# A change to a kernel

A Trainium2 kernel in raw Bass. Each change is traced through the code before it is run; then its result is given, and at the end why.

## The inputs

From the reference program:

~~~python
kernel_name = 'mk_macaron_d1_jaxref_r4_98a085'
_drawn_inputs = setup_inputs
def setup_inputs(seed: int=0):
    np.random.seed(seed)
    _w = jnp.asarray
    def _L0_attn_setup():
        import jax, jax.numpy as jnp
        import numpy as np
        B, T = (4, 512)
        D_MODEL = 256
        N_HEADS = 8
        HEAD_DIM = 64
        KV_LRANK = 64
        def _orthogonalize_per_head(w):
            chunks = w.reshape(N_HEADS, HEAD_DIM, D_MODEL)
            def ns(m):
                A = m @ m.T
                Bm = 1.5 * jnp.eye(HEAD_DIM, dtype=m.dtype) - 0.5 * A
                return Bm @ m
            return jax.vmap(ns)(chunks).reshape(w.shape)
        key = jax.random.key(seed)
        ks = jax.random.split(key, 6)
        def lin(k, out_dim, in_dim):
            bound = 1.0 / np.sqrt(in_dim)
            return jax.random.uniform(k, (out_dim, in_dim), jnp.float32, -bound, bound)
        Wq = _orthogonalize_per_head(lin(ks[0], N_HEADS * HEAD_DIM, D_MODEL))
        return {'x': jax.random.normal(ks[1], (B, T, D_MODEL), jnp.float32), 'Wq': Wq, 'Wkv_down': lin(ks[2], KV_LRANK, D_MODEL), 'Wk_up': lin(ks[3], N_HEADS * HEAD_DIM, KV_LRANK), 'Wv_up': lin(ks[4], N_HEADS * HEAD_DIM, KV_LRANK), 'Wo': lin(ks[5], D_MODEL, N_HEADS * HEAD_DIM)}
    _L0_attn_in = _L0_attn_setup()
    def _L0_ffn_setup():
        import jax, jax.numpy as jnp
        import numpy as np
        B, S, H, I, E = (2, 1024, 256, 128, 8)
        key = jax.random.key(seed)
        ks = jax.random.split(key, 5)
        scale_h = 1.0 / np.sqrt(H)
        scale_i = 1.0 / np.sqrt(I)
        return {'hidden_states': jax.random.normal(ks[0], (B, S, H), dtype=jnp.float32), 'gate_w': jax.random.normal(ks[1], (E, H), dtype=jnp.float32) * scale_h, 'w_gate': jax.random.normal(ks[2], (E, I, H), dtype=jnp.float32) * scale_h, 'w_up': jax.random.normal(ks[3], (E, I, H), dtype=jnp.float32) * scale_h, 'w_down': jax.random.normal(ks[4], (E, H, I), dtype=jnp.float32) * scale_i}
    _L0_ffn_in = _L0_ffn_setup()
    _d = {'L0_attn_x': _L0_attn_in['x'], 'L0_attn_Wq': _L0_attn_in['Wq'], 'L0_attn_Wkv_down': _L0_attn_in['Wkv_down'], 'L0_attn_Wk_up': _L0_attn_in['Wk_up'], 'L0_attn_Wv_up': _L0_attn_in['Wv_up'], 'L0_attn_Wo': _L0_attn_in['Wo'], 'L0_ffn_gate_w': _L0_ffn_in['gate_w'], 'L0_ffn_w_gate': _L0_ffn_in['w_gate'], 'L0_ffn_w_up': _L0_ffn_in['w_up'], 'L0_ffn_w_down': _L0_ffn_in['w_down']}
    _x0 = _d['L0_attn_x']
    _d['L0_attn_x'] = jax.random.normal(jax.random.fold_in(jax.random.key(seed), 1), (4, 1024, 256), dtype=_x0.dtype)
    del _x0
    return _d
def setup_inputs(seed=0):
    import zlib
    import numpy as np
    out = dict(_drawn_inputs(seed))
    spreads = {}
    factors = {'L0_attn_Wq': 3.989,
     'L0_attn_Wkv_down': 4.05,
     'L0_attn_Wk_up': 3.821,
     'L0_attn_Wv_up': 3.5,
     'L0_attn_Wo': 3.448}
    for name, (base, spread) in spreads.items():
        noise = np.random.default_rng([zlib.crc32(name.encode()), seed]).standard_normal(out[name].shape)
        drawn = base * np.exp(spread * noise) if base else spread * noise
        out[name] = jnp.asarray(drawn.astype(out[name].dtype))
    for name, factor in factors.items():
        out[name] = (out[name] * factor).astype(out[name].dtype)
    return out
~~~

## The kernel

This version passes the check below. Parts that the changes do not touch are left out, as marked.

~~~python
from contextlib import ExitStack
import concourse.bass as bass
from concourse import mybir
from concourse.alu_op_type import AluOpType as ALU
ACT = mybir.ActivationFunctionType
F32 = mybir.dt.float32
BF16 = mybir.dt.bfloat16
F32R = mybir.dt.float32r
I32 = mybir.dt.int32
AX_X = mybir.AxisListType.X
ds = bass.ds
P = 128
D = 256
DC = D // P
BATCH = 4
SEQ = 1024
TOK = BATCH * SEQ
NT = TOK // P
HEADS = 8
HD = 64
PAIRS = HEADS // 2
EXPERTS = 8
INNER = 128
SLOT_TILES = NT + EXPERTS
SLOTS = SLOT_TILES * P
EPS = 1e-5
SCALE = HD ** -0.5
HALF = 512
QT = SEQ // P
KT = SEQ // P
STEPS = 2 * KT
# ... lines 32 to 45 stand in the diff
def build(nc, x_in, gate_t, w_gu, w_dn, w_q, w_k, w_v, w_o_t, w_kvd, out):
    with ExitStack() as ctx:
        def sb(name, shape, dt=F32):
            return ctx.enter_context(nc.sbuf_tensor(name, shape, dt))
        sems = {}
        def sem(name):
# ... lines 52 to 59 stand in the diff
        keys_next = sb("keys_next", [P, 2, SEQ], F32R)
        keys_now = sb("keys_now", [P, 2, SEQ], F32R)
        latent_next = sb("latent_next", [P, KT, HD])
# ... lines 63 to 69 stand in the diff
        before = sb("before", [P, P])
        ones = sb("ones", [P, P])
# ... lines 72 to 74 left out
        st = sb("st", [P, 8, NT])
        slots = sb("slots", [P, NT], I32)
        slot_row = sb("slot_row", [P, NT], I32)
# ... lines 78 to 85 stand in the diff
        tile_experts = sb("tile_experts", [P, SLOT_TILES // RING + 1], I32)
        logits = sb("logits", [P, NT * EXPERTS])
# ... lines 88 to 93 left out
        xn_t = arena_a[:, :].rearrange("p (c n) -> p c n", c=DC)
        gu_sb = arena_a[:, 0:4096].rearrange("p (e c n) -> p e c n", e=EXPERTS, c=DC)
# ... lines 96 to 102 stand in the diff
            return arena_a[:, 6144 + n * 256:6144 + (n + 1) * 256].rearrange("p (t e) -> p t e", e=EXPERTS)
# ... lines 104 to 107 left out
        def take(n, w):
            a = take_at[0]
# ... lines 110 to 119 stand in the diff
        rows_t = take(2, D)
        hid_t = take(2, INNER)
        assert take_at[0] <= 8192
        ps = [ctx.enter_context(nc.psum_tensor(f"ps{i}", [P, 2, HALF], F32)) for i in range(3)]
        ps_o = ctx.enter_context(nc.psum_tensor("ps_o", [P, HALF], F32))
        ps_x = ctx.enter_context(nc.psum_tensor("ps_x", [P, HALF], F32))
        banks = [ps[i][:, j, :] for i in range(3) for j in range(2)] + [ps_o[:, :], ps_x[:, :]]
        ps_s = ps[0:2]
# ... lines 128 to 134 stand in the diff
            body(0, True)
            with eng.Fori(1, n) as i:
                body(i, False)
        block = ctx.enter_context(nc.Block())
        def pe_transposed(pe, tag):
            def logit(i, k):
                n = 2 * i + k
                pe.wait_ge(sem(f"col_ready_{tag}"), n + 1)
                for j in range(2):
                    for c in range(DC):
                        last = nc.tensor.matmul(banks[2][:, ds((2 * n + j) * EXPERTS, EXPERTS)],
                                                x_col[:, k, j * D + c * P:j * D + (c + 1) * P], gate_w[:, c, :],
                                                start=(c == 0), stop=(c == DC - 1))
                last.then_inc(sem(f"logit_{tag}"), 1)
            start = EARLY if tag == "f2" else 0
            def body(i, first):
                for k in range(2):
                    n = 2 * i + k
                    pe.wait_ge(sem(f"row_ready_{tag}"), 2 * n + 2)
                    if not first:
                        pe.wait_ge(sem(f"col_ready_{tag}"), n - 1)
                    for j in range(2):
                        for c in range(DC):
                            last = nc.tensor.transpose(banks[k][:, j * D + c * P:j * D + (c + 1) * P],
                                                       x_row[:, k, j * D + c * P:j * D + (c + 1) * P], ident[:, :])
                    last.then_inc(sem(f"row_turned_{tag}"), 1)
                    if k == 1:
                        logit(i, 0)
                    elif not first and not (isinstance(i, int) and 2 * i == start):
                        logit(i - 1, 1)
# ... lines 165 to 171 left out
            def body(i, first, between=None):
                for k in range(2):
                    n = 2 * i + k
                    if k == 1 and between:
                        between()
                    act.wait_ge(sem(f"row_turned_{tag}"), n + 1)
                    if not first:
                        act.wait_ge(sem(f"logit_{tag}"), n - 1)
                    nc.scalar.activation(x_col[:, k, :], banks[k], ACT.Copy).then_inc(sem(f"col_ready_{tag}"), 1)
# ... lines 181 to 191 left out
            def body(i, first):
                for k in range(2):
                    for j in range(2):
                        t = 4 * i + 2 * k + j
                        if not first and j == 0:
                            dve.wait_ge(sem(f"row_turned_{tag}"), 2 * i + k - 1)
                        nc.vector.tensor_scalar(x_row[:, k, j * D:(j + 1) * D], x_tile(t), st[:, 4, ds(t, 1)],
                                                st[:, 5, ds(t, 1)], ALU.mult, ALU.add) \
                            .then_inc(sem(f"row_ready_{tag}"), 1)
            if tag == "f1":
                def arrived(g):
                    dve.wait_ge(sem(f"x_loaded{g}"), 16)
                    with dve.Fori(g * NT // LOADS, (g + 1) * NT // LOADS) as t:
                        tile_stats(t, tag)
# ... lines 206 to 218 left out
        def link(ins):
            link_count[0] += 1
            ins.then_inc(sem("dve_link"), 1)
            nc.vector.wait_ge(sem("dve_link"), link_count[0])
        def tile_stats(t, tag):
            nc.vector.bn_stats(stats[:, ds(t, 1), :], x_tile(t)).then_inc(sem(f"stats_{tag}"), 1)
        def dve_stats(dve, tag, t0, t1, part=0):
# ... lines 226 to 249 left out
        def act_std(act, tag, t0=0, t1=NT, part=0):
            act.wait_ge(sem(f"var_{tag}"), part + 1)
            nc.scalar.activation(st[:, 3, t0:t1], st[:, 1, t0:t1], ACT.Sqrt).then_inc(sem(f"std_{tag}"), 1)
        def dve_route(dve, tag):
# ... lines 254 to 263 left out
            nc.vector.tensor_copy(st[:, 7, :], top).then_inc(sem(f"top_{tag}"), 1)
# ... lines 265 to 267 left out
            link(nc.vector.tensor_tensor(one_hot, rank, top.unsqueeze(2).to_broadcast(wide), ALU.is_equal))
            nc.vector.tensor_copy(route_tmp(0), one_hot).then_inc(sem(f"one_hot_{tag}"), 1)
# ... lines 270 to 277 stand in the diff
            link(nc.vector.tensor_copy(a, counts))
# ... lines 279 to 284 left out
            n, up, end, base, tmp = (small[:, j, :] for j in range(5))
# ... lines 286 to 305 left out
            at_row, lo = st[:, 1, :], st[:, 2, :]
            link(nc.vector.tensor_scalar(slot_row[:, :], slots[:, :], 7, 7, ALU.logical_shift_right,
# ... lines 308 to 314 stand in the diff
            for g in range(RING):
                ts = slice(g * NT // RING, (g + 1) * NT // RING)
                lows = [P, NT // RING, P]
                nc.vector.tensor_tensor(hot_lo[:, ts, :], lo[:, ts].unsqueeze(2).to_broadcast(lows),
                                        count_p[:, :].unsqueeze(1).to_broadcast(lows), ALU.is_equal) \
# ... lines 320 to 336 stand in the diff
            padded = arena_a[:, 6144 + 1450:6144 + 1450 + SLOT_TILES + RING + LAG]
            cnt = padded[:, LAG:LAG + SLOT_TILES]
# ... lines 339 to 351 left out
        def pe_tokens(pe, tag):
            pe.wait_ge(sem(f"hot_id_{tag}"), 2)
# ... lines 354 to 366 stand in the diff
            hot = route_tmp(0).rearrange("p t e -> p (t e)")
# ... lines 368 to 370 left out
                .then_inc(sem(f"ranks_{tag}"), 1)
# ... lines 372 to 433 stand in the diff
                    last = nc.tensor.transpose(banks[k % 2][:, c * P:(c + 1) * P], rows_in[:, k, c * P:(c + 1) * P],
                                               ident[:, :])
                last.then_inc(sem(f"in_turned_{tag}"), 1)
            digits, ready = [], []
# ... lines 438 to 440 left out
            def gate_up(t, k, e):
                pe.wait_ge(sem(f"rows_{tag}"), t + 1)
                if old(t, 2):
                    pe.wait_ge(sem(f"hid_{tag}"), t - 1)
                for c in range(DC):
                    last = nc.tensor.matmul(banks[2 + k % 2][:, 0:2 * INNER], rows_t[:, k % 2, c * P:(c + 1) * P],
                                            gu_rows[:, ds(e * (DC * 2 * INNER) + c * 2 * INNER, 2 * INNER)],
                                            start=(c == 0), stop=(c == DC - 1))
                last.then_inc(sem(f"gate_up_{tag}"), 1)
            def turn_hidden(t, k):
                pe.wait_ge(sem(f"hid_{tag}"), t + 1)
                if old(t, 2):
                    pe.wait_ge(sem(f"hid_t_{tag}"), t - 1)
                nc.tensor.transpose(banks[4 + k % 2][:, 0:P], hid[:, k % 2, :], ident[:, :]) \
                    .then_inc(sem(f"hid_turned_{tag}"), 1)
            def down(t, k, e):
                pe.wait_ge(sem(f"hid_t_{tag}"), t + 1)
                if old(t, 2):
                    pe.wait_ge(sem(f"y_ready_{tag}"), t - 1)
# ... lines 460 to 565 stand in the diff
                                        start=(d == 0), stop=(d == DC - 1))
            last.then_inc(sem("q_made"), 1)
        def act_queries(act, slot, c, n, bank):
            act.wait_ge(sem("q_made"), n + 1)
            nc.scalar.activation(q_hi[:, slot, c * HALF:(c + 1) * HALF], bank, ACT.Copy).then_inc(sem("q_hi"), 1)
# ... lines 571 to 696 left out
        STEP_B = PAIRS * STEPS
        SUM_B = PAIRS * 2 * (KT - 1)
        NORM_B = PAIRS * 2 - 1 + QUARTERS
        def pe_attention(pe):
# ... lines 701 to 717 left out
            pe.wait_ge(sem("q_fill"), 4)
            def batch(b):
# ... lines 720 to 751 left out
                    last.then_inc(sem("valued"), 1)
# ... lines 753 to 858 left out
                def project(t):
                    if t >= 2:
                        pe.wait_ge(sem("att_added"), QT * b + t - 1)
                    else:
                        pe.wait_ge(sem("max_taken"), MAXES * PAIRS * b + MAXES * (PAIRS + (not last_batch)))
# ... lines 864 to 867 left out
                    last.then_inc(sem("projected"), 1)
# ... lines 869 to 876 left out
                pe.wait_ge(sem("att_added"), QT * b + QT)
            with pe.Fori(0, BATCH - 1) as b:
                batch(b)
# ... lines 880 to 885 stand in the diff
                act_latents(act, 0, j, banks[4 + j])
# ... lines 887 to 891 left out
            def batch(b):
# ... lines 893 to 897 left out
                def exps(p, s):
                    c, kt = s // KT, s % KT
                    n = p * STEPS + s
                    act.wait_ge(sem("scored"), STEP_B * b + n + 1)
# ... lines 902 to 911 left out
                            act.wait_ge(sem("valued"), STEP_B * b + used_val + 1)
# ... lines 913 to 915 left out
                    act.wait_ge(sem("valued"), STEP_B * b + p * STEPS + (c + 1) * KT)
# ... lines 917 to 959 left out
                            act_early_rows(act, following)
# ... lines 961 to 967 stand in the diff
                        after_values(p, d)
# ... lines 969 to 974 left out
            with act.Fori(0, BATCH - 1) as b:
# ... lines 976 to 992 stand in the diff
                dve_queries(dve, n // 2, n % 2, n, banks[n])
            queries(0)
            queries(1)
            for m in range(MAXES):
                dve_max(dve, m, m)
                if m in (3, 6):
# ... lines 999 to 1006 stand in the diff
                def max_next(p):
# ... lines 1008 to 1017 left out
                def normalize(p, c, first, n):
                    dve.wait_ge(sem("o_copied"), 2 * PAIRS * b + 2 * p + c + 1)
                    o = att_o[:, p, c * HALF + first:c * HALF + first + n]
                    nc.vector.tensor_tensor(o, o, denom[:, c, first:first + n], ALU.mult).then_inc(sem("normed"), 1)
# ... lines 1022 to 1061 left out
                    nc.vector.tensor_tensor(x, x, ps_m[t % 2][:, 0:D], ALU.add).then_inc(sem("att_added"), 1)
                    dve.wait_ge(sem("att_added"), QT * b + t + 1)
                    tile_stats(b * QT + t, "f2")
# ... lines 1065 to 1074 left out
            dve.wait_ge(sem("att_added"), NT)
        def pool_attention(pool):
            def batch(b):
                for p in range(PAIRS):
                    for c in range(2):
                        for kt in range(1, KT):
                            n = p * STEPS + c * KT + kt
                            k = 2 * p + c
                            pool.wait_ge(sem("exp_done"), STEP_B * b + n + 1)
                            if kt == 1:
                                pool.wait_ge(sem("valued"), STEP_B * b + n)
# ... lines 1086 to 1090 left out
            with pool.Fori(0, BATCH - 1) as b:
# ... lines 1092 to 1097 stand in the diff
            sp.wait_ge(sem("lat_rows"), 2)
            batch()
            sp.wait_ge(sem("q_fill"), 4)
# ... lines 1101 to 1107 left out
            with sp.Fori(0, BATCH - 1) as b:
# ... lines 1109 to 1115 stand in the diff
        @block.sync
        def _(sp):
            for g in range(LOADS):
                n = NT // LOADS
                sp.dma_start(x_res[:, g * n * D:(g + 1) * n * D].rearrange("p (t d) -> p t d", d=D),
# ... lines 1121 to 1135 stand in the diff
                pool.affine_select(out=base, in_=base, pattern=[[-1, P]], compare_op=compare, fill=fill,
                                   base=0, channel_multiplier=1).then_inc(sem(name), 1)
            pool.memset(ones[:, :], 1.0).then_inc(sem("filled"), 1)
            pool.memset(ident[:, :], 0.0).then_inc(sem("filled"), 1)
            pool.memset(before[:, :], 0.0).then_inc(sem("filled"), 1)
            pool.wait_ge(sem("filled"), 3)
            mask(ident, ALU.not_equal, "masks", 1.0, ident[:, :])
# ... lines 1143 to 1171 stand in the diff
            for half in range(2):
                act.dma_start(kvd[:, :, half * HD:(half + 1) * HD], w_kvd).then_inc(sem("consts_loaded"), 16)
            for dst, src in ((q_raw, w_q), (k_raw, w_k), (v_raw, w_v), (o_raw, w_o_t)):
                act.dma_start(dst, src).then_inc(sem("raw_loaded"), 16)
# ... lines 1176 to 1182 stand in the diff
                    act.wait_ge(sem("folded"), 4 * p + 2 * a + 1)
# ... lines 1184 to 1190 left out
            act_attention(act)
# ... lines 1192 to 1198 stand in the diff
            pe.wait_ge(sem("consts_loaded"), 48)
# ... lines 1200 to 1206 stand in the diff
            for p in range(PAIRS):
                for a in range(2):
# ... lines 1209 to 1211 left out
                    for c in range(DC):
                        last = nc.tensor.matmul(banks[5 + a][:, 256 * c:256 * c + HD], q_raw[h, p, c * P:(c + 1) * P],
                                                k_raw[h, p, :], start=True, stop=True)
                    last.then_inc(sem("folded"), 1)
# ... lines 1216 to 1218 left out
            pe_attention(pe)
# ... lines 1220 to 1225 stand in the diff
           L0_ffn_gate_w, L0_ffn_w_gate, L0_ffn_w_up, L0_ffn_w_down):
# ... lines 1227 to 1251 left out
~~~

## The check

Each version is built for the chip and then run in the instruction-level simulator with its race detector on. The run must end, and the outputs must be finite and agree with the reference within bounds. A version can fail by a data race, a semaphore race, a deadlock, NaN or inf, wrong values, a read of memory that it has not written, or a refusal by the build. The simulator fills memory that was never written with NaN and refuses most reads of bytes that still belong to an earlier tile. The race detector takes semaphore waits and drains, with what follows from them, as order. Queue order serves between TensorE's matmuls and transposes, except in the row-tile case below; on another engine it does not order a compute instruction's write after an earlier compute instruction's read, whatever the distance. It also counts as data races, when nothing orders them, two engines on one PSUM bank and 32-partition quadrant, reads included; two matmuls from different row tiles of one tiling mode into one bank and quadrant; and two Pool instructions in which different Q7 cores both read or both write the same 16 partitions, the cores being counted from each operand's start partition. A wait on an engine's compute instruction covers its earlier compute instructions. Most reads of SBUF or PSUM bytes last written under another tensor's name are refused, padding included.

## Change 1, to the kernel above

~~~diff
--- before.py
+++ after.py
@@ -32,14 +32,16 @@
 BLOCKS = STEPS // 2
 MAXES = QT * 2
 LOADS = 4
+MID_LOADS = 8
 LAG = 3
 RING = 4
+HELD = 2 * RING
+PARTS = 3
 ROW_PAIRS = QT // 2
 QUERY_BLOCKS = (3, 4)
 ROUTER_BLOCKS = ((0, 7), (1, 0), (1, 7), (2, 0), (2, 3), (2, 4), (2, 7), (3, 0), (3, 3), (3, 4), (3, 6), (3, 7))
 EARLY = len(ROUTER_BLOCKS)
 MAX_PIECES = MAXES // BLOCKS
-BACK = QT + ROW_PAIRS + 2
 FOLD_O = (7, 4)
 QUARTERS = HALF // P
 PROBS = 2
@@ -52,8 +54,9 @@
             if name not in sems:
                 sems[name] = ctx.enter_context(nc.semaphore(name))
             return sems[name]
-        scaled_x = nc.dram_tensor("scaled_x", [TOK, D], F32, kind="Internal").ap()
-        sorted_y = nc.dram_tensor("sorted_y", [SLOTS, D], F32, kind="Internal").ap()
+        x_mid = nc.dram_tensor("x_mid", [TOK + P, D], F32, kind="Internal").ap()
+        x_late = nc.dram_tensor("x_late", [TOK, D], F32, kind="Internal").ap()
+        w_centred = nc.dram_tensor("w_centred", [P, EXPERTS * DC * 2 * INNER], F32, kind="Internal").ap()
         x_res = sb("x_res", [P, NT * D])
         arena_a = sb("arena_a", [P, DC * TOK])
         arena_b = sb("arena_b", [P, 8192])
@@ -63,7 +66,7 @@
         latent_now = sb("latent_now", [P, KT, HD])
         row_pairs = sb("row_pairs", [P, 2, 2 * D])
         q_split = sb("q_split", [P, PAIRS, 2, SEQ], F32R)
-        q_shift = sb("q_shift", [P, 2, 2, SEQ], F32R)
+        shift_sb = sb("shift_sb", [P, SEQ + P], F32R)
         w_qk = sb("w_qk", [P, DC, PAIRS, P])
         w_vo = sb("w_vo", [P, PAIRS, D])
         ident = sb("ident", [P, P])
@@ -78,8 +81,14 @@
         token_of = sb("token_of", [P, SLOT_TILES], I32)
         rows_store = sb("rows_store", [P, RING, 2 * D])
         hot_lo = sb("hot_lo", [P, NT, P], BF16)
-        hot_hi = sb("hot_hi", [P, NT, SLOT_TILES], BF16)
-        hot_id = sb("hot_id", [P, NT, 2, SLOT_TILES], BF16)
+        hot_id = sb("hot_id", [P, NT, 3, SLOT_TILES], BF16)
+        hot_hi = hot_id[:, :, 2, :]
+        hot_scale = sb("hot_scale", [P, NT, PARTS, SLOT_TILES], BF16)
+        scale_part = sb("scale_part", [P, PARTS, NT], BF16)
+        scale_of = sb("scale_of", [P, SLOT_TILES])
+        token_to = sb("token_to", [P, SLOT_TILES], I32)
+        centre = sb("centre", [P, 2, P])
+        spare = sb("spare", [P, 1])
         count_p = sb("count_p", [P, P])
         row0 = sb("row0", [P, SLOT_TILES])
         my_p = sb("my_p", [P, 1])
@@ -96,7 +105,7 @@
         dn_sb = arena_a[:, 4096:6144].rearrange("p (e n) -> p e n", e=EXPERTS)
         q_hi, q_lo = q_split[:, :, 0, :], q_split[:, :, 1, :]
         k_hi, k_lo = 0, 1
-        shift_row, shift_ones = q_shift[:, 0, 0, :], q_shift[:, 0, 1, 0:P]
+        shift_row, shift_ones = shift_sb[:, 0:SEQ], shift_sb[:, SEQ:SEQ + P]
         gu_rows = arena_a[:, 0:4096]
         dn_rows = arena_a[:, 4096:6144]
         def route_tmp(n):
@@ -110,10 +119,11 @@
             take_at[0] += n * w
             return arena_b[:, a:a + n * w].rearrange("p (b n) -> p b n", b=n)
         q_raw, k_raw, v_raw, o_raw = take(PAIRS, D), take(PAIRS, HD), take(PAIRS, HD), take(PAIRS, D)
-        rows_back = take(RING, D)
-        rows_in = take(RING, D)
+        rows_in = take(HELD, D)
         x_row, x_col = row_pairs, rows_store[:, 0:2, :]
         denom = rows_store[:, 2:4, :]
+        x_rows = x_in.rearrange("b t d -> (b t) d")
+        out_rows = out.rearrange("b t d -> (b t) d")
         silu_g = take(2, INNER)
         hid = take(2, INNER)
         y_rows = take(RING, D)
@@ -128,7 +138,8 @@
         ps_m = [ps[2][:, j, :] for j in range(2)]
         head_rows = [slice(a * HD, (a + 1) * HD) for a in range(2)]
         x_tiles = x_in.rearrange("b (t p) d -> p (b t) d", p=P)
-        out_tiles = out.rearrange("b (t p) d -> p (b t) d", p=P)
+        mid_tiles = x_mid[0:TOK, :].rearrange("(t p) d -> p t d", p=P)
+        late_tiles = x_late.rearrange("(t p) d -> p t d", p=P)
         def x_tile(t):
             return x_res[:, ds(t * D, D)] if not isinstance(t, int) else x_res[:, t * D:(t + 1) * D]
         def each(eng, n, body):
@@ -270,8 +281,8 @@
             dve.wait_ge(sem(f"exp_top_{tag}"), 1)
             link(nc.vector.tensor_scalar(st[:, 3, :], st[:, 3, :], 1.0, None, ALU.add))
             link(nc.vector.reciprocal(st[:, 3, :], st[:, 3, :]))
-            nc.vector.tensor_tensor(st[:, 4, :], st[:, 4, :], st[:, 3, :], ALU.mult)
-            nc.vector.tensor_tensor(st[:, 5, :], st[:, 5, :], st[:, 3, :], ALU.mult).then_inc(sem(f"scale_{tag}"), 1)
+            nc.vector.tensor_tensor(st[:, 4, :], st[:, 4, :], st[:, 3, :], ALU.mult) \
+                .then_inc(sem(f"scale_{tag}"), 1)
             dve.wait_ge(sem(f"ranks_{tag}"), 2)
             a, b = route_tmp(0), route_tmp(3)
             counts = banks[4][:, 0:NT * EXPERTS].rearrange("p (t e) -> p t e", e=EXPERTS)
@@ -308,7 +319,7 @@
                                          ALU.logical_shift_left))
             link(nc.vector.tensor_copy(at_row, slot_row[:, :]))
             highs = [P, NT, SLOT_TILES]
-            nc.vector.tensor_tensor(hot_hi[:, :, :], at_row.unsqueeze(2).to_broadcast(highs),
+            nc.vector.tensor_tensor(hot_hi, at_row.unsqueeze(2).to_broadcast(highs),
                                     row0[:, :].unsqueeze(1).to_broadcast(highs), ALU.is_equal) \
                 .then_inc(sem(f"hot_hi_{tag}"), 1)
             link(nc.vector.tensor_tensor(lo, top, at_row, ALU.subtract))
@@ -320,17 +331,35 @@
                     .then_inc(sem(f"hot_lo_{tag}"), 1)
                 if g == 0:
                     dve.wait_ge(sem(f"hot_hi_{tag}"), 1)
-                    nc.vector.tensor_tensor(hot_id[:, :, 0, :], hot_hi[:, :, :],
+                    nc.vector.tensor_tensor(hot_id[:, :, 0, :], hot_hi,
                                             count_p[:, 0:NT].unsqueeze(2).to_broadcast(highs), ALU.mult) \
                         .then_inc(sem(f"hot_id_{tag}"), 1)
+            scale, rest = st[:, 4, :], st[:, 5, :]
+            dve.wait_ge(sem(f"scale_{tag}"), 1)
+            link(nc.vector.tensor_copy(scale_part[:, 0, :], scale))
+            link(nc.vector.tensor_tensor(rest, scale, scale_part[:, 0, :], ALU.subtract))
+            link(nc.vector.tensor_copy(scale_part[:, 1, :], rest))
+            link(nc.vector.tensor_tensor(rest, rest, scale_part[:, 1, :], ALU.subtract))
+            link(nc.vector.tensor_copy(scale_part[:, 2, :], rest))
+            for j in range(PARTS):
+                nc.vector.tensor_tensor(hot_scale[:, :, j, :], hot_hi,
+                                        scale_part[:, j, :].unsqueeze(2).to_broadcast(highs), ALU.mult) \
+                    .then_inc(sem(f"hot_scale_{tag}"), 1)
             dve.wait_ge(sem(f"tokens_{tag}"), 1)
-            parts = banks[5][:, 0:2 * SLOT_TILES].rearrange("p (a h) -> p a h", a=2)
+            parts = banks[5][:, 0:3 * SLOT_TILES].rearrange("p (a h) -> p a h", a=3)
             in_tile, ids = route_tmp(0)[:, 0:5, :], route_tmp(3)[:, 0:5, :]
             in_tile, ids = (v.rearrange("p t e -> p (t e)") for v in (in_tile, ids))
             link(nc.vector.tensor_copy(in_tile, parts[:, 1, :]))
             link(nc.vector.scalar_tensor_tensor(ids, parts[:, 0, :], float(P), in_tile, ALU.mult, ALU.add))
             nc.vector.tensor_copy(token_of[:, :], ids).then_inc(sem(f"token_of_{tag}"), 1)
+            link(nc.vector.scalar_tensor_tensor(in_tile, parts[:, 2, :], spare[:, 0:1], ids, ALU.mult, ALU.add))
+            nc.vector.tensor_scalar(token_to[:, :], in_tile, spare[:, 0:1], None, ALU.subtract) \
+                .then_inc(sem(f"token_to_{tag}"), 1)
             return u
+        def dve_slot_scales(dve, tag):
+            dve.wait_ge(sem(f"slot_scales_{tag}"), 1)
+            parts = banks[4][:, 0:PARTS * SLOT_TILES].rearrange("p (a h) -> p h a", a=PARTS)
+            nc.vector.tensor_reduce(scale_of[:, :], parts, AX_X, ALU.add).then_inc(sem(f"scale_of_{tag}"), 1)
         def dve_tile_experts(dve, tag, ends):
             tiles = [P, SLOT_TILES, EXPERTS]
             cmp_a = arena_a[:, 6144 + 1024:6144 + 1024 + SLOT_TILES * EXPERTS].rearrange("p (t e) -> p t e", e=EXPERTS)
@@ -354,13 +383,35 @@
             for t in range(NT):
                 if t % (NT // RING) == 0:
                     pe.wait_ge(sem(f"hot_lo_{tag}"), t // (NT // RING) + 1)
-                last = nc.tensor.matmul(banks[5][:, 0:2 * SLOT_TILES], hot_lo[:, t, :],
+                last = nc.tensor.matmul(banks[5][:, 0:3 * SLOT_TILES], hot_lo[:, t, :],
                                         hot_id[:, t, :, :].rearrange("p a h -> p (a h)"),
                                         start=(t == 0), stop=(t == NT - 1))
             last.then_inc(sem(f"tokens_{tag}"), 1)
+        def pe_slot_scales(pe, tag):
+            pe.wait_ge(sem(f"hot_scale_{tag}"), PARTS)
+            for t in range(NT):
+                last = nc.tensor.matmul(banks[4][:, 0:PARTS * SLOT_TILES], hot_lo[:, t, :],
+                                        hot_scale[:, t, :, :].rearrange("p a h -> p (a h)"),
+                                        start=(t == 0), stop=(t == NT - 1))
+            last.then_inc(sem(f"slot_scales_{tag}"), 1)
+        def pe_centre(pe, experts):
+            for e in experts:
+                if e >= 2:
+                    pe.wait_ge(sem("centred"), e - 1)
+                for c in range(DC):
+                    for d in range(DC):
+                        last = nc.tensor.matmul(banks[6 + e % 2][:, c * 2 * INNER:(c + 1) * 2 * INNER],
+                                                centre[:, int(c != d), :], gu_sb[:, e, d, :],
+                                                start=(d == 0), stop=(d == DC - 1))
+                last.then_inc(sem("centre_made"), 1)
+        def act_centre(act, experts):
+            for e in experts:
+                act.wait_ge(sem("centre_made"), e + 1)
+                nc.scalar.activation(gu_sb[:, e, :, :], banks[6 + e % 2].rearrange("p (c n) -> p c n", c=DC), ACT.Copy) \
+                    .then_inc(sem("centred"), 1)
         def act_hot_id(act, tag):
             act.wait_ge(sem(f"hot_hi_{tag}"), 1)
-            nc.scalar.activation(hot_id[:, :, 1, :], hot_hi[:, :, :], ACT.Copy, scale=my_p[:, 0:1]) \
+            nc.scalar.activation(hot_id[:, :, 1, :], hot_hi, ACT.Copy, scale=my_p[:, 0:1]) \
                 .then_inc(sem(f"hot_id_{tag}"), 1)
         def pe_ranks(pe, tag):
             pe.wait_ge(sem(f"one_hot_{tag}"), 1)
@@ -372,62 +423,40 @@
         def act_exp_top(act, tag):
             act.wait_ge(sem(f"top_{tag}"), 1)
             nc.scalar.activation(st[:, 3, :], st[:, 7, :], ACT.Exp, scale=-1.0).then_inc(sem(f"exp_top_{tag}"), 1)
-        def act_scaled_rows(act, tag):
-            act.wait_ge(sem(f"scale_{tag}"), 1)
-            def body(i, first):
-                for k in range(RING):
-                    if not first:
-                        act.wait_ge(sem(f"stored{k}_{tag}"), 16 * i)
-                    for j in range(2):
-                        t = 2 * (RING * i + k) + j
-                        nc.scalar.activation(rows_store[:, k, j * D:(j + 1) * D], x_tile(t), ACT.Identity,
-                                             bias=st[:, 5, ds(t, 1)], scale=st[:, 4, ds(t, 1)]) \
-                            .then_inc(sem(f"scaled_{tag}"), 1)
-            last = NT // (2 * RING) - 1
-            body(0, True)
-            with act.Fori(1, last) as i:
-                body(i, False)
-            act_hot_id(act, tag)
-            body(last, False)
-        def sp_scaled_rows(sp, tag):
-            def body(i, first):
-                for k in range(RING):
-                    n = RING * i + k
-                    row = n * 2 * P if first else sp.snap(n * 2 * P)
-                    sp.wait_ge(sem(f"scaled_{tag}"), 2 * n + 2)
-                    sp.dma_start(scaled_x[ds(row, 2 * P), :].rearrange("(j p) d -> p j d", j=2),
-                                 rows_store[:, k, :].rearrange("p (j d) -> p j d", j=2)) \
-                        .then_inc(sem(f"stored{k}_{tag}"), 16)
-            body(0, True)
-            with sp.Fori(1, NT // (2 * RING)) as i:
-                body(i, False)
-        def pool_sorted_rows(pool, tag):
-            for k in range(RING):
-                pool.wait_ge(sem(f"stored{k}_{tag}"), 16 * (NT // (2 * RING)))
+        def pool_rows(pool, tag, source, target):
+            def gather(t):
+                pool.indirect_dma_start(rows_in[:, t % HELD, :], None, source,
+                                        bass.IndirectOffsetOnAxis(ap=token_of[:, t:t + 1], axis=0)) \
+                    .then_inc(sem(f"in{t % HELD}_{tag}"), 16)
+            def scatter(t):
+                pool.wait_ge(sem(f"y_ready_{tag}"), t + 1)
+                pool.indirect_dma_start(target, bass.IndirectOffsetOnAxis(ap=token_to[:, t:t + 1], axis=0),
+                                        y_rows[:, t % RING, :], None, bounds_check=target.shape[0] - 1,
+                                        oob_is_err=False).then_inc(sem(f"y_stored{t % RING}_{tag}"), 16)
             pool.wait_ge(sem(f"token_of_{tag}"), 1)
+            for t in range(HELD):
+                gather(t)
+            pool.wait_ge(sem(f"token_to_{tag}"), 1)
             for t in range(SLOT_TILES):
-                k = t % RING
-                if t >= RING:
-                    pool.wait_ge(sem(f"in_turned_{tag}"), t - RING + 1)
-                pool.indirect_dma_start(rows_in[:, k, :], None, scaled_x[:, :],
-                                        bass.IndirectOffsetOnAxis(ap=token_of[:, t:t + 1], axis=0)) \
-                    .then_inc(sem(f"in{k}_{tag}"), 16)
+                scatter(t)
+                if t + HELD < SLOT_TILES:
+                    gather(t + HELD)
         def old(t, n):
             return not isinstance(t, int) or t >= n
         def in_range(t):
             return not isinstance(t, int) or 0 <= t < SLOT_TILES
         def expert_tiles(eng, tile):
             for t in range(RING):
-                tile(t, t % RING, False)
+                tile(t, t, False)
             with eng.Fori(0, (SLOT_TILES // RING - 2) // 2) as i:
                 for h in range(2):
                     for k in range(RING):
-                        tile(2 * RING * i + RING * (h + 1) + k, k, h == 0)
+                        tile(HELD * i + RING * (h + 1) + k, (RING * (h + 1) + k) % HELD, h == 0)
             for t in range(SLOT_TILES - RING, SLOT_TILES + LAG + 1):
-                tile(t, t % RING, t < SLOT_TILES)
+                tile(t, t % HELD, t < SLOT_TILES)
         def pe_experts(pe, tag):
             def turn(t, k):
-                pe.wait_ge(sem(f"in{k}_{tag}"), 16 * (t // RING + 1) if isinstance(t, int) else (t - k) * 4 + 16)
+                pe.wait_ge(sem(f"in{k}_{tag}"), 16 * (t // HELD + 1) if isinstance(t, int) else (t - k) * 2 + 16)
                 if old(t, 2):
                     pe.wait_ge(sem(f"rows_{tag}"), t - 1)
                 for c in range(DC):
@@ -460,106 +489,92 @@
                 nc.tensor.matmul(banks[6 + k % 2][:, 0:D], hid_t[:, k % 2, :], dn_rows[:, ds(e * D, D)],
                                  start=True, stop=True).then_inc(sem(f"down_{tag}"), 1)
             def tile(t, k, ahead):
-                if k == 0 and not ready:
+                if k % RING == 0 and not ready:
                     load_experts(t // RING)
-                if k == 0:
+                if k % RING == 0:
                     digits[:] = ready.pop()
                 if in_range(t):
-                    gate_up(t, k, digits[k + LAG])
+                    gate_up(t, k, digits[k % RING + LAG])
                 if in_range(t - LAG):
-                    down(t - LAG, (k - LAG) % RING, digits[k])
-                if k == 2 and ahead:
+                    down(t - LAG, (k - LAG) % HELD, digits[k % RING])
+                if k % RING == 2 and ahead:
                     load_experts(t // RING + 1)
                 if in_range(t + 2):
-                    turn(t + 2, (k + 2) % RING)
+                    turn(t + 2, (k + 2) % HELD)
                 if in_range(t - 1):
-                    turn_hidden(t - 1, (k - 1) % RING)
+                    turn_hidden(t - 1, (k - 1) % HELD)
+            if tag == "f1":
+                pe.wait_ge(sem("centred"), EXPERTS)
             pe.wait_ge(sem(f"experts_loaded_{tag}"), 32)
             pe.wait_ge(sem(f"tile_expert_{tag}"), 1)
             turn(0, 0)
             turn(1, 1)
             expert_tiles(pe, tile)
         def act_experts(act, tag):
-            def y_out(t, k):
-                act.wait_ge(sem(f"down_{tag}"), t + 1)
-                if old(t, RING):
-                    act.wait_ge(sem(f"y_stored{k}_{tag}"), 16 * (t // RING) if isinstance(t, int) else (t - k) * 4)
-                nc.scalar.activation(y_rows[:, k, :], banks[6 + k % 2][:, 0:D], ACT.Copy) \
-                    .then_inc(sem(f"y_ready_{tag}"), 1)
+            def copy_in(t, k):
+                act.wait_ge(sem(f"in_turned_{tag}"), t + 1)
+                if old(t, 2):
+                    act.wait_ge(sem(f"gate_up_{tag}"), t - 1)
+                nc.scalar.activation(rows_t[:, k % 2, :], banks[k % 2][:, 0:D], ACT.Copy) \
+                    .then_inc(sem(f"rows_{tag}"), 1)
+            def copy_hidden(t, k):
+                act.wait_ge(sem(f"hid_turned_{tag}"), t + 1)
+                if old(t, 2):
+                    act.wait_ge(sem(f"down_{tag}"), t - 1)
+                nc.scalar.activation(hid_t[:, k % 2, :], banks[4 + k % 2][:, 0:P], ACT.Copy) \
+                    .then_inc(sem(f"hid_t_{tag}"), 1)
             def silu(t, k):
                 act.wait_ge(sem(f"gate_up_{tag}"), t + 1)
                 if old(t, 2):
                     act.wait_ge(sem(f"hid_{tag}"), t - 1)
-                nc.scalar.activation(silu_g[:, k % 2, :], banks[2 + k % 2][:, 0:INNER], ACT.Silu) \
+                nc.scalar.activation(silu_g[:, k % 2, :], banks[2 + k % 2][:, 0:INNER], ACT.Silu,
+                                     scale=scale_of[:, ds(t, 1)]) \
                     .then_inc(sem(f"silu_{tag}"), 1)
-            def store(t, k):
-                row = t * P if isinstance(t, int) else act.snap(t * P)
-                act.wait_ge(sem(f"y_ready_{tag}"), t + 1)
-                act.dma_start(sorted_y[ds(row, P), :], y_rows[:, k, :]).then_inc(sem(f"y_stored{k}_{tag}"), 16)
             def tile(t, k, ahead):
                 if in_range(t):
                     silu(t, k)
-                if in_range(t - LAG):
-                    y_out(t - LAG, (k - LAG) % RING)
-                if in_range(t - LAG - 1):
-                    store(t - LAG - 1, (k - LAG - 1) % RING)
+                if in_range(t + 2):
+                    copy_in(t + 2, (k + 2) % HELD)
+                if in_range(t - 1):
+                    copy_hidden(t - 1, (k - 1) % HELD)
+            copy_in(0, 0)
+            copy_in(1, 1)
+            act.wait_ge(sem(f"scale_of_{tag}"), 1)
             expert_tiles(act, tile)
         def dve_experts(dve, tag):
-            def copy_in(t, k):
-                dve.wait_ge(sem(f"in_turned_{tag}"), t + 1)
-                if old(t, 2):
-                    dve.wait_ge(sem(f"gate_up_{tag}"), t - 1)
-                nc.vector.tensor_copy(rows_t[:, k % 2, :], banks[k % 2][:, 0:D]).then_inc(sem(f"rows_{tag}"), 1)
-            def copy_hidden(t, k):
-                dve.wait_ge(sem(f"hid_turned_{tag}"), t + 1)
-                if old(t, 2):
-                    dve.wait_ge(sem(f"down_{tag}"), t - 1)
-                nc.vector.tensor_copy(hid_t[:, k % 2, :], banks[4 + k % 2][:, 0:P]).then_inc(sem(f"hid_t_{tag}"), 1)
             def gated(t, k):
                 dve.wait_ge(sem(f"silu_{tag}"), t + 1)
                 if old(t, 2):
                     dve.wait_ge(sem(f"hid_turned_{tag}"), t - 1)
-                nc.vector.tensor_tensor(hid[:, k % 2, :], silu_g[:, k % 2, :], banks[2 + k % 2][:, INNER:2 * INNER],
-                                        ALU.mult).then_inc(sem(f"hid_{tag}"), 1)
+                nc.vector.scalar_tensor_tensor(hid[:, k % 2, :], banks[2 + k % 2][:, INNER:2 * INNER],
+                                               scale_of[:, ds(t, 1)], silu_g[:, k % 2, :], ALU.mult, ALU.mult) \
+                    .then_inc(sem(f"hid_{tag}"), 1)
+            def add_rows(t, k):
+                dve.wait_ge(sem(f"down_{tag}"), t + 1)
+                if old(t, RING):
+                    r = k % RING
+                    dve.wait_ge(sem(f"y_stored{r}_{tag}"), 16 * (t // RING) if isinstance(t, int) else (t - r) * 4)
+                nc.vector.scalar_tensor_tensor(y_rows[:, k % RING, :], banks[6 + k % 2][:, 0:D], 0.5, rows_in[:, k, :],
+                                               ALU.mult, ALU.add).then_inc(sem(f"y_ready_{tag}"), 1)
             def tile(t, k, ahead):
                 if in_range(t):
                     gated(t, k)
-                if in_range(t + 2):
-                    copy_in(t + 2, (k + 2) % RING)
-                if in_range(t - 1):
-                    copy_hidden(t - 1, (k - 1) % RING)
-            copy_in(0, 0)
-            copy_in(1, 1)
+                if in_range(t - LAG):
+                    add_rows(t - LAG, (k - LAG) % HELD)
             expert_tiles(dve, tile)
-        def pool_gather(pool, tag):
+        def pool_fill_shift(pool):
+            pool.memset(shift_row.bitcast(F32), 0.0).then_inc(sem("q_fill"), 1)
+            pool.memset(shift_ones.bitcast(F32), 0.0).then_inc(sem("q_fill"), 1)
+            pool.wait_ge(sem("q_fill"), 2)
+            for a in range(2):
+                pool.memset(shift_ones[a * HD:a * HD + 1, :].bitcast(F32), 1.0).then_inc(sem("q_fill"), 1)
+        def sp_mid_loads(sp):
             for k in range(RING):
-                pool.wait_ge(sem(f"y_stored{k}_{tag}"), 16 * (SLOT_TILES // RING))
-            for t in range(NT):
-                k = t % RING
-                if t >= RING:
-                    pool.wait_ge(sem(f"ffn_added_{tag}"), t - RING + 1)
-                if tag == "f1" and t == NT // 2:
-                    pool.memset(shift_row.bitcast(F32), 0.0).then_inc(sem("q_fill"), 1)
-                    pool.memset(shift_ones.bitcast(F32), 0.0).then_inc(sem("q_fill"), 1)
-                    pool.wait_ge(sem("q_fill"), 2)
-                    for a in range(2):
-                        pool.memset(shift_ones[a * HD:a * HD + 1, :].bitcast(F32), 1.0).then_inc(sem("q_fill"), 1)
-                pool.indirect_dma_start(rows_back[:, k, :], None, sorted_y[:, :],
-                                        bass.IndirectOffsetOnAxis(ap=slots[:, t:t + 1], axis=0)) \
-                    .then_inc(sem(f"gathered{k}_{tag}"), 16)
-        def dve_gathered(dve, tag, i, k):
-            t = RING * i + k
-            dve.wait_ge(sem(f"gathered{k}_{tag}"), 16 * i + 16)
-            nc.vector.scalar_tensor_tensor(x_tile(t), rows_back[:, k, :], 0.5, x_tile(t),
-                                           ALU.mult, ALU.add).then_inc(sem(f"ffn_added_{tag}"), 1)
-            if tag == "f1":
-                dve.wait_ge(sem(f"ffn_added_{tag}"), t + 1)
-                tile_stats(t, "att")
-        def dve_gather(dve):
-            with dve.Fori(0, NT // RING) as i:
-                for k in range(RING):
-                    dve_gathered(dve, "f2", i, k)
-            dve.wait_ge(sem("ffn_added_f2"), NT)
+                sp.wait_ge(sem(f"y_stored{k}_f1"), 16 * (SLOT_TILES // RING))
+            for g in range(MID_LOADS):
+                n = NT // MID_LOADS
+                sp.dma_start(x_res[:, g * n * D:(g + 1) * n * D].rearrange("p (t d) -> p t d", d=D),
+                             mid_tiles[:, g * n:(g + 1) * n, :]).then_inc(sem(f"mid_loaded{g}"), 16)
         def pe_queries(pe, slot, c, tokens, bank):
             for d in range(DC):
                 last = nc.tensor.matmul(bank, w_qk[:, d, slot, :], xn_t[:, d, ds(tokens, HALF)],
@@ -880,6 +895,7 @@
             batch(BATCH - 1)
         def act_attention(act):
             act_std(act, "att", 0, QT)
+            act.wait_ge(sem("centred_stored"), 16)
             for i in range(ROW_PAIRS):
                 act_columns(act, 0, i, banks[i])
             for j in range(2):
@@ -961,7 +977,7 @@
                 for p in range(PAIRS):
                     if last_batch and p == PAIRS - 2:
                         act.wait_ge(sem("q_made"), 2 * PAIRS * BATCH)
-                        act.dma_start(gu_sb, w_gu).then_inc(sem("experts_loaded_f2"), 16)
+                        act.dma_start(gu_rows, w_centred).then_inc(sem("experts_loaded_f2"), 16)
                         act.dma_start(dn_sb, w_dn).then_inc(sem("experts_loaded_f2"), 16)
                     for d in range(BLOCKS):
                         before_values(p, d)
@@ -976,17 +992,18 @@
                 batch(b)
             batch(BATCH - 1)
         def dve_attention(dve):
-            def gathered(t):
-                dve_gathered(dve, "f1", t // RING, t % RING)
+            def arrived(t):
+                n = NT // MID_LOADS
+                if t % n == 0:
+                    dve.wait_ge(sem(f"mid_loaded{t // n}"), 16)
+                tile_stats(t, "att")
             for t in range(QT):
-                gathered(t)
+                arrived(t)
             dve_stats(dve, "att", 0, QT)
             for i in range(ROW_PAIRS):
                 dve_norm_rows(dve, 0, i)
-                gathered(QT + i)
             for j in range(2):
                 dve_keys_lo(dve, 0, j, banks[4 + j])
-                gathered(QT + ROW_PAIRS + j)
             for j in range(2):
                 dve_latent_rows(dve, 0, j, banks[4 + j])
             def queries(n):
@@ -999,8 +1016,8 @@
                     queries(m // 3 + 1)
                 if m == MAXES // 2 - 1:
                     dve_shift(dve, MAXES // 2, 0, 0)
-                for t in range(BACK + m * (NT - BACK) // MAXES, BACK + (m + 1) * (NT - BACK) // MAXES):
-                    gathered(t)
+                for t in range(QT + m * (NT - QT) // MAXES, QT + (m + 1) * (NT - QT) // MAXES):
+                    arrived(t)
             dve_stats(dve, "att", QT, NT, 1)
             def batch(b):
                 last_batch = isinstance(b, int)
@@ -1092,6 +1109,11 @@
                 batch(b)
             batch(BATCH - 1)
         def sp_attention(sp):
+            def late_rows(t0, n, added):
+                sp.wait_ge(sem("att_added"), added)
+                sp.dma_start(late_tiles[:, ds(t0, n), :],
+                             x_res[:, ds(t0 * D, n * D)].rearrange("p (t d) -> p t d", d=D)) \
+                    .then_inc(sem("late_stored"), 16)
             def batch():
                 for src, dst in ((keys_next, keys_now), (latent_next, latent_now)):
                     sp.dma_start(dst[:, :, :].bitcast(F32), src[:, :, :].bitcast(F32)).then_inc(sem("batch_ready"), 16)
@@ -1109,7 +1131,11 @@
                 pairs(b, False)
                 sp.wait_ge(sem("valued"), STEP_B * b + STEP_B)
                 batch()
+                t0 = sp.snap(b * QT)
+                late_rows(t0, QT, QT * b + QT)
             pairs(BATCH - 1, True)
+            for t in range(NT - QT, NT, 2):
+                late_rows(t, 2, t + 2)
             sp.wait_ge(sem("batch_ready"), 32 * BATCH)
             for c in range(2):
                 sp.wait_ge(sem(f"shift_placed{c}"), 32 * BATCH * PAIRS)
@@ -1121,15 +1147,13 @@
                              x_tiles[:, g * n:(g + 1) * n, :]).then_inc(sem(f"x_loaded{g}"), 16)
             sp.dma_start(gu_sb, w_gu).then_inc(sem("experts_loaded_f1"), 16)
             sp.dma_start(dn_sb, w_dn).then_inc(sem("experts_loaded_f1"), 16)
-            sp_scaled_rows(sp, "f1")
+            sp.wait_ge(sem("centred"), EXPERTS)
+            sp.wait_ge(sem("y_ready_f1"), RING)
+            sp.dma_start(w_centred, gu_rows).then_inc(sem("centred_stored"), 16)
+            sp_mid_loads(sp)
             sp_attention(sp)
-            sp_scaled_rows(sp, "f2")
-            with sp.Fori(0, NT) as t:
-                col = sp.snap(t * D)
-                sp.wait_ge(sem("ffn_added_f2"), t + 1)
-                sp.dma_start(out_tiles[:, ds(t, 1), :], x_res[:, ds(col, D)].unsqueeze(1)) \
-                    .then_inc(sem("out_stored"), 16)
-            sp.wait_ge(sem("out_stored"), 16 * NT)
+            for k in range(RING):
+                sp.wait_ge(sem(f"y_stored{k}_f2"), 16 * (SLOT_TILES // RING))
         @block.gpsimd
         def _(pool):
             def mask(dst, compare, name, fill, base):
@@ -1143,29 +1167,31 @@
             mask(before, ALU.is_ge, "masks", 1.0, before[:, :])
             pool.iota(small[:, 7, :], [[-1, EXPERTS]], base=EXPERTS, channel_multiplier=0,
                       allow_small_or_imprecise_dtypes=True).then_inc(sem("masks"), 1)
-            for table, pattern, slope in ((count_p, [[1, P]], 0), (row0, [[P, SLOT_TILES]], 0), (my_p, [[0, 1]], 1)):
-                pool.iota(table[:, :], pattern, base=0, channel_multiplier=slope,
+            for table, pattern, slope, base in ((count_p, [[1, P]], 0, 0), (row0, [[P, SLOT_TILES]], 0, 0),
+                                                (my_p, [[0, 1]], 1, 0), (spare, [[0, 1]], -1, -TOK)):
+                pool.iota(table[:, :], pattern, base=base, channel_multiplier=slope,
                           allow_small_or_imprecise_dtypes=True).then_inc(sem("tables"), 1)
-            pool_sorted_rows(pool, "f1")
-            pool_gather(pool, "f1")
+            pool_fill_shift(pool)
+            pool_rows(pool, "f1", x_rows, x_mid)
             pool_attention(pool)
-            pool.wait_ge(sem("valued"), STEP_B * BATCH)
-            pool_sorted_rows(pool, "f2")
-            pool_gather(pool, "f2")
+            pool.wait_ge(sem("late_stored"), 16 * (BATCH - 1 + QT // 2))
+            pool_rows(pool, "f2", x_late, out_rows)
         @block.vector
         def _(dve):
             for tag in ("f1", "f2"):
                 dve_rows(dve, tag)
                 if tag == "f1":
                     dve.wait_ge(sem("masks"), 3)
-                    dve.wait_ge(sem("tables"), 3)
+                    nc.vector.tensor_scalar(centre[:, 0, :], ident[:, :], -1.0 / D, None, ALU.add) \
+                        .then_inc(sem("centre_ready"), 1)
+                    nc.vector.memset(centre[:, 1, :], -1.0 / D).then_inc(sem("centre_ready"), 1)
+                    dve.wait_ge(sem("tables"), 4)
                 ends = dve_route(dve, tag)
                 dve_tile_experts(dve, tag, ends)
+                dve_slot_scales(dve, tag)
                 dve_experts(dve, tag)
                 if tag == "f1":
                     dve_attention(dve)
-                else:
-                    dve_gather(dve)
         @block.scalar
         def _(act):
             act.dma_start(gate_w[:, :, :], gate_t).then_inc(sem("consts_loaded"), 16)
@@ -1176,7 +1202,9 @@
             act_std(act, "f1", 0, NT // LOADS)
             act_transposed(act, "f1")
             act_exp_top(act, "f1")
-            act_scaled_rows(act, "f1")
+            act_centre(act, range(0, 4))
+            act_hot_id(act, "f1")
+            act_centre(act, range(4, EXPERTS))
             act_experts(act, "f1")
             for p in range(PAIRS):
                 for a in range(2):
@@ -1192,7 +1220,7 @@
             act_std(act, "f2", 2 * EARLY, NT, 1)
             act_transposed(act, "f2")
             act_exp_top(act, "f2")
-            act_scaled_rows(act, "f2")
+            act_hot_id(act, "f2")
             act_experts(act, "f2")
         @block.tensor
         def _(pe):
@@ -1200,7 +1228,12 @@
             pe.wait_ge(sem("masks"), 3)
             pe_transposed(pe, "f1")
             pe_ranks(pe, "f1")
+            pe.wait_ge(sem("experts_loaded_f1"), 32)
+            pe.wait_ge(sem("centre_ready"), 2)
+            pe_centre(pe, range(0, 4))
             pe_tokens(pe, "f1")
+            pe_slot_scales(pe, "f1")
+            pe_centre(pe, range(4, EXPERTS))
             pe_experts(pe, "f1")
             pe.wait_ge(sem("y_ready_f1"), SLOT_TILES)
             pe.wait_ge(sem("raw_loaded"), 64)
@@ -1220,6 +1253,7 @@
             pe_transposed(pe, "f2")
             pe_ranks(pe, "f2")
             pe_tokens(pe, "f2")
+            pe_slot_scales(pe, "f2")
             pe_experts(pe, "f2")
 _OUT = ((BATCH, SEQ, D), "float32")
 def kernel(L0_attn_x, L0_attn_Wq, L0_attn_Wkv_down, L0_attn_Wk_up, L0_attn_Wv_up, L0_attn_Wo,
~~~

### Trace

1. The hunks, in order.
 - Constants: `HELD = 8`, `MID_LOADS = 8`, `PARTS = 3`; `BACK` goes.
 - DRAM: `x_mid` [4224, 256], `x_late`, `w_centred` replace `scaled_x`, `sorted_y`.
 - SBUF: `shift_sb` replaces `q_shift`; `hot_hi` becomes plane 2 of `hot_id`; new `hot_scale`, `scale_part`, `scale_of`, `token_to`, `centre`, `spare`.
 - `arena_b`: `rows_in` grows to 8 rows; `rows_back` goes.
 - Routing: the scale is split in three, bank 5 widens to 120 columns, bank 4 gets slot scales.
 - `pe_centre`/`act_centre`: banks 6 and 7, `gu_sb` rewritten in place.
 - `pool_rows` gathers raw rows and scatters results; ACT takes the copies and DVE the residual add.
 - SP gets `sp_mid_loads`, `late_rows`, the `w_centred` store; `mid_loaded` replaces `gathered` in attention.

2. Space per partition. `q_shift` was 16384 bytes and `shift_sb` is 4608. Added: `hot_scale` 7680, `centre` 1024, and about 550 for the small ones. Moving `hot_hi` into `hot_id` is neutral. The sum shrinks. In `arena_b`, 8 rows replace 4 + 4.

3. Does centring give the same function? `centre[:, 0]` is I - 1/256 and `centre[:, 1]` is -1/256, so a chunk becomes W minus its mean over D. The raw row times that equals the centred row times W. The scale then multiplies the silu input and the up half, as the old row scaling by `st[:, 4]` did. `add_rows` forms 0.5*down + x, the old residual. The three bf16 parts carry the fp32 scale closely, and each slot takes at most one token. The values agree.

4. Is the in-place centring ordered? PE waits `experts_loaded_f1` 32 and `centre_ready` 2. For e = 2 it waits `centred` 1, so bank 6 is drained; for e = 7 it waits 6. ACT writes `gu_sb[:, e]` only after `centre_made` e+1, when all four matmuls of that expert have read it. The two accumulation groups of a bank run one after the other on disjoint columns. `pe_experts` waits `centred` 8 before banks 6 and 7 serve `down`.

5. Can the new interleaving lock? PE runs ranks, centres 0..3, tokens, scales, centres 4..7. ACT runs centres 0..3, `act_hot_id`, centres 4..7. DVE needs `ranks` and `exp_top`, both issued ahead of the centring. `hot_scale` is made before DVE waits on `tokens`, and PE asks for it after tokens. No cycle.

6. Same-engine hazards in routing. Each split step is linked, and `dve.wait_ge(sem(f"hot_hi_{tag}"), 1)` precedes the `hot_hi` readers. `token_to` reads `in_tile` after a link. Bank 4 counts were read before `hot_scale` increments, so `pe_slot_scales` may overwrite. `gated` reads `scale_of` after `silu`, which ACT issues after waiting for `scale_of`; that closes the DVE read-after-write.

7. `spare` is -4096 - p. An occupied slot gives ids + spare - spare = ids. An empty one gives 0 - spare = 4096 + p. In f1 that is row 4096..4223 of 4224. In f2 `bounds_check` is 4095 with `oob_is_err=False`, so it is dropped. Pads gather token 0, which is valid data, and their scale is 0.

8. The expert pipeline. First trip: gathers 0..7 fill `rows_in`; PE turns 0 and 1, and ACT copies them. At t = 12 (k = 4), `turn(14, 6)` waits (14 - 6)*2 + 16 = 32, the second use of slot 6. Gather 14 follows scatter 6, which waits `y_ready` 7, hence DVE has read `rows_in[:, 6]`; PE's read precedes that through `down`. `add_rows(9, 1)` has r = 1 and waits (9 - 1)*4 = 32, two stores of slot 1. At symbolic t = 1 the wait is 0. Last: `turn(39, 7)` waits 80, five uses; t = 42 runs `add_rows(39, 7)`, waiting 144. The order at tile t needs `y_ready` only up to t-5 for `turn(t+2)`, so eight slots suffice.

9. Are the PSUM pairs covered? Banks 0/1: `turn(t)` waits `rows` t-1, from ACT. Banks 2/3: ACT reads, then DVE after `silu`, then PE after `hid` t-1. Banks 4/5: `hid_t` (ACT) precedes `down` on PE, ahead of the next turn into the bank. Banks 6/7: `y_ready` t-1. Every engine hand-over has a semaphore.

10. Do the pad scatters race? Scatters t and t+1 may both be in flight: `y_ready` t+1 implies only the store of t-4. With 4096 tokens in 40 tiles, trailing empty tiles write rows 4096..4223 repeatedly. The Trainium skill says two DMAs through one engine are not ordered, so these writes are unordered on the chip. Nothing reads these rows, since `mid_tiles` takes `x_mid[0:TOK, :]`, so no value depends on them. Real token rows are distinct across tiles. Whether the detector resolves data-dependent scatter rows is not shown; treating the full target as written would also flag the f2 scatters. This stays open.

11. DRAM hand-overs. SP waits all four `y_stored{k}_f1` at 160 before reading `x_mid`, and each load has its own `mid_loaded{g}`. DVE waits it at t % 4 == 0; the max loop covers tiles 8..31 exactly. `late_rows` waits `att_added` b*8 + 8; Pool waits 16*(3 + 4) = 112, the full total of seven stores. `w_centred` is stored after `centred` 8; ACT waits `centred_stored` before overwriting `arena_a` and before reloading.

12. Does `late_rows` in the SP loop block the next batch? It needs `att_added` of batch b, produced at the end of that batch, and PE itself waits for the same count before continuing. The body of `pairs` is left out, so its lookahead cannot be checked; the printed PE wait makes a cycle unlikely.

13. Arena reuse after f1: PE waits `y_ready_f1` 40 before folding, and attention on DVE starts only after `mid_loaded0`, hence after every scatter has read `y_rows`. In f2 the gathers follow `late_stored` 112, after all attention output. `pool_fill_shift` waits `q_fill` 2 before the single-row memsets, which also covers the earlier Pool instructions when core 0 writes partition 64.

14. Legality: `gated` and `add_rows` each take one PSUM tensor; Pool touches none; the scatters and gathers are issued from GpSimd; `silu` takes a per-partition scale.

15. Weighing: semaphore counts, ring slots, values and space all close. The riskiest new access is the scatter to the shared spare rows, a possible data race; for real rows, distinct tokens and the `y_stored` waits close it. The forecast leans to a pass, with the data race as the main alternative.

Verdict before the run: it passes the check (chance of passing: 66 in 100).

### Result

The version failed with a data race.

~~~text
RaceCondition: Single-core race (core 0)
WRITE(x_mid) without proper synchronization with prior op WRITE(x_mid) that updates y_stored3_f1 to 144, but this WRITE only waited on y_stored3_f1 >= 128. Both are SDMA packets (numbered per (queue, engine) ring, over the whole run, in the order their producers registered them): prior is packet #75 on SWDGE queue 0 (qPoolDynamic) engine 8; current is packet #76 on SWDGE queue 0 (qPoolDynamic) engine 8: same ring (engine 8), but no packet from #75 up to (not including) #76 carries DMB or WB, and a bit on the later packet itself orders nothing before it. Remedy: DMB or WB on the earlier packet  [cut]
Prior Instruction I-489 :  PL DMACopy out=[dt.float32@x_mid_set:[[256, 4224], [1, 256]]] in=[dt.float32@arena_b_set+5888:[[8192, 128], [1, 256]], dt.int32@token_to_set+35:[[40, 128], [1, 1]], R[Pool_val_4223_487]] queue=qPoolDynamic mode=Copy oob_is_err=False cce_op=AluOpType.bypass single_packet=False ant_dge_precooked=False  update:S[y_stored3_f1]+=16
Current Instruction I-493 :  PL DMACopy out=[dt.float32@x_mid_set:[[256, 4224], [1, 256]]] in=[dt.float32@arena_b_set+5120:[[8192, 128], [1, 256]], dt.int32@token_to_set+36:[[40, 128], [1, 1]], R[Pool_val_4223_491]] queue=qPoolDynamic mode=Copy oob_is_err=False cce_op=AluOpType.bypass single_packet=False ant_dge_precooked=False  update:S[y_stored0_f1]+=16
~~~

## Trying a fix

Step 10 found it: scatters 35 (`y_stored3_f1` to 144) and 36 share pad rows of `x_mid`, and only 128 had been waited for. The 4223 bound admits them. Repair: an `x_mid` of TOK rows makes `bounds_check` 4095, dropping pads as `out_rows` does, without serialising scatters.

~~~diff
--- before.py
+++ after.py
@@ -55,5 +55,5 @@
                 sems[name] = ctx.enter_context(nc.semaphore(name))
             return sems[name]
-        x_mid = nc.dram_tensor("x_mid", [TOK + P, D], F32, kind="Internal").ap()
+        x_mid = nc.dram_tensor("x_mid", [TOK, D], F32, kind="Internal").ap()
         x_late = nc.dram_tensor("x_late", [TOK, D], F32, kind="Internal").ap()
         w_centred = nc.dram_tensor("w_centred", [P, EXPERTS * DC * 2 * INNER], F32, kind="Internal").ap()
~~~

Empty slots carry indices from 4096 up, so every pad write is now dropped; occupied slots carry distinct tokens, leaving no row that two scatters both write. `mid_tiles` still fits, and semaphore counts stay. The risk is that a scatter with all rows dropped behaves badly, which f2 already relied on, or that a fault in attention or f2, hidden by the early stop, appears. A pass is more likely. Chance of passing: 74 in 100.

The patched version passed the check.

The pass confirms that the scatters into `x_mid` no longer collide, and that scatters whose empty slots are dropped still complete their counts in f1 and f2; the patched version was not run on a chip. It cures the fault: the shared rows no longer exist, so the duplicate writes are not made. No wait is added, and the overlap of successive scatters is kept. It gives up only the P spare rows. No other printed place needs mending.

## Why change 1 failed

The rule comes from the message and from the Trainium skill's page on DMA: a write after an earlier write is not ordered, even within one ring. Before the change each tile's store went to its own rows, `sorted_y[ds(row, P), :]`, pads included.

On a chip the rows would hold one or a mixture of writes, but `mid_tiles` reads `x_mid[0:TOK, :]` only, so no output depends on them: the checker alone objects (not run).

The trace in hindsight. Step 10 reached the right place and then left it open: "Whether the detector resolves data-dependent scatter rows is not shown". That question did not need an answer for f1. If actual rows are compared, trailing tiles share rows 4096 and up; if the whole target counts, they overlap as well. The patched version's pass favours the first reading, since its scatters still share one target. That nothing reads the rows decides only the values, not a write against a write.

A count would have made it certain rather than possible, given experts padded to whole tiles (part of that layout is left out): at most 39 of 40 tiles are used, so tile 39 is empty, and tile 38 is empty or, if all 39 are used, has at least 7 empty slots. Step 15's "distinct tokens and the `y_stored` waits close it" covers real rows only, and those waits reach back four tiles, not one.

To carry over. When padding slots of successive scatters are sent to shared dump rows inside the target, check that each scatter waits for the previous one's full completion, even if the rows are never read; a bound that drops the padding avoids those writes.
